# Re-timing of the layer-1 FFN chunks and the softplus(dt) chain in the hand-built slot plan, with removal of semaphores no longer used

A Trainium2 kernel in raw Bass, reviewed for correctness before it was run.

## The reference

~~~python
import numpy as np
import jax
import jax.numpy as jnp
def _softmax(x, axis=-1):
    return jax.nn.softmax(x, axis=axis)
def _gelu(x):
    return jax.nn.gelu(x, approximate=True)
def _silu(x):
    return jax.nn.silu(x)
def _sigmoid(x):
    return jax.nn.sigmoid(x)
def _layernorm(x, axis=-1, eps=1e-05):
    m = jnp.mean(x, axis=axis, keepdims=True)
    v = jnp.var(x, axis=axis, keepdims=True)
    return (x - m) / jnp.sqrt(v + eps)
def _scatter_add(tgt, idx, src, axis=0):
    return tgt.at[idx].add(src)
def _segment_sum(src, seg, n):
    return jax.ops.segment_sum(src, seg, n)
kernel_name = 'mk_prb_d2_jaxref_r8_ee508c'
def setup_inputs(seed: int=0):
    np.random.seed(seed)
    _w = jnp.asarray
    def _L0_attn_setup():
        import jax, jax.numpy as jnp
        import numpy as np
        from jax import lax
        H = 128
        EXPAND = 2
        I = EXPAND * H
        N = 16
        K = 4
        R = 64
        EPS = 1e-06
        B_SZ, L = (2, 128)
        def rmsnorm(x, w):
            v = jnp.mean(x.astype(jnp.float32) ** 2, axis=-1, keepdims=True)
            return w * (x * jax.lax.rsqrt(v + EPS)).astype(x.dtype)
        key = jax.random.key(seed)
        ks = jax.random.split(key, 10)
        s = 0.02
        inp = {'hidden_states': jax.random.normal(ks[0], (B_SZ, L, H), jnp.float32), 'in_proj_w': jax.random.normal(ks[1], (2 * I, H), jnp.float32) * s, 'conv_w': jax.random.normal(ks[2], (I, 1, K), jnp.float32) * s, 'conv_b': jnp.zeros((I,), jnp.float32), 'x_proj_w': jax.random.normal(ks[3], (R + 2 * N, I), jnp.float32) * s, 'dt_proj_w': jax.random.normal(ks[4], (I, R), jnp.float32) * s, 'dt_proj_b': jax.random.normal(ks[5], (I,), jnp.float32) * 0.1, 'dt_ln_w': jnp.ones((R,), jnp.float32), 'b_ln_w': jnp.ones((N,), jnp.float32), 'c_ln_w': jnp.ones((N,), jnp.float32), 'A_log': jnp.log(jnp.broadcast_to(jnp.arange(1, N + 1, dtype=jnp.float32)[None, :], (I, N))), 'D': jnp.ones((I,), jnp.float32), 'out_proj_w': jax.random.normal(ks[6], (H, I), jnp.float32) * s}
        return inp
    _L0_attn_in = _L0_attn_setup()
    def _L0_ffn_setup():
        import jax, jax.numpy as jnp
        import numpy as np
        D_MODEL = 128
        D_FF = 512
        NUM_EXPERTS = 8
        key = jax.random.key(seed)
        ks = jax.random.split(key, 8)
        scale_in = 1.0 / np.sqrt(D_MODEL)
        scale_ff = 1.0 / np.sqrt(D_FF)
        x = jax.random.normal(ks[0], (4, 256, D_MODEL), dtype=jnp.float32)
        gate_w = jax.random.uniform(ks[1], (NUM_EXPERTS, D_MODEL), jnp.float32, -scale_in, scale_in)
        gate_b = jax.random.uniform(ks[2], (NUM_EXPERTS,), jnp.float32, -scale_in, scale_in)
        expert_bias = jnp.zeros((NUM_EXPERTS,), dtype=jnp.float32)
        w1 = jax.random.uniform(ks[3], (NUM_EXPERTS, D_MODEL, D_FF), jnp.float32, -scale_in, scale_in)
        b1 = jax.random.uniform(ks[4], (NUM_EXPERTS, D_FF), jnp.float32, -scale_in, scale_in)
        w2 = jax.random.uniform(ks[5], (NUM_EXPERTS, D_FF, D_MODEL), jnp.float32, -scale_ff, scale_ff)
        b2 = jax.random.uniform(ks[6], (NUM_EXPERTS, D_MODEL), jnp.float32, -scale_ff, scale_ff)
        return {'x': x, 'gate_w': gate_w, 'gate_b': gate_b, 'expert_bias': expert_bias, 'w1': w1, 'b1': b1, 'w2': w2, 'b2': b2}
    _L0_ffn_in = _L0_ffn_setup()
    def _L1_attn_setup():
        import jax, jax.numpy as jnp
        import numpy as np
        import math
        EMBED_DIM = 128
        NUM_HEADS = 16
        HEAD_DIM = EMBED_DIM // NUM_HEADS
        WINDOW_SIZE = 64
        BATCH = 2
        SEQ_LEN = 256
        def _sliding_window_mask(seq_len: int, window_size: int) -> jnp.ndarray:
            i = jnp.arange(seq_len)[:, None]
            j = jnp.arange(seq_len)[None, :]
            allowed = jnp.abs(i - j) <= window_size // 2
            return jnp.where(allowed, 0.0, -jnp.inf).astype(jnp.float32)
        def _split_heads(t):
            b, s, d = t.shape
            return t.reshape(b, s, NUM_HEADS, HEAD_DIM).transpose(0, 2, 1, 3)
        key = jax.random.key(seed)
        ks = jax.random.split(key, 9)
        s = 1.0 / math.sqrt(EMBED_DIM)
        inp = {'x': jax.random.normal(ks[0], (BATCH, SEQ_LEN, EMBED_DIM), dtype=jnp.float32), 'Wq': jax.random.normal(ks[1], (EMBED_DIM, EMBED_DIM), dtype=jnp.float32) * s, 'bq': jnp.zeros((EMBED_DIM,), dtype=jnp.float32), 'Wk': jax.random.normal(ks[2], (EMBED_DIM, EMBED_DIM), dtype=jnp.float32) * s, 'bk': jnp.zeros((EMBED_DIM,), dtype=jnp.float32), 'Wv': jax.random.normal(ks[3], (EMBED_DIM, EMBED_DIM), dtype=jnp.float32) * s, 'bv': jnp.zeros((EMBED_DIM,), dtype=jnp.float32), 'Wo': jax.random.normal(ks[4], (EMBED_DIM, EMBED_DIM), dtype=jnp.float32) * s, 'bo': jnp.zeros((EMBED_DIM,), dtype=jnp.float32)}
        return inp
    _L1_attn_in = _L1_attn_setup()
    def _L1_ffn_setup():
        import jax, jax.numpy as jnp
        import numpy as np
        DIM = 128
        HIDDEN = 384
        SCALE = 1.0 / 127.0
        def _dequant(w_int, dtype):
            return w_int.astype(dtype) * jnp.asarray(SCALE, dtype)
        key = jax.random.key(seed)
        k_x, k_g, k_u, k_d = jax.random.split(key, 4)
        x = jax.random.normal(k_x, (4, 256, DIM), dtype=jnp.float32)
        w_gate = jax.random.randint(k_g, (HIDDEN, DIM), -127, 128, dtype=jnp.int32)
        w_up = jax.random.randint(k_u, (HIDDEN, DIM), -127, 128, dtype=jnp.int32)
        w_down = jax.random.randint(k_d, (DIM, HIDDEN), -127, 128, dtype=jnp.int32)
        return {'x': x, 'w_gate': w_gate, 'w_up': w_up, 'w_down': w_down}
    _L1_ffn_in = _L1_ffn_setup()
    _d = {'L0_attn_hidden_states': _L0_attn_in['hidden_states'], 'L0_attn_in_proj_w': _L0_attn_in['in_proj_w'], 'L0_attn_conv_w': _L0_attn_in['conv_w'], 'L0_attn_conv_b': _L0_attn_in['conv_b'], 'L0_attn_x_proj_w': _L0_attn_in['x_proj_w'], 'L0_attn_dt_proj_w': _L0_attn_in['dt_proj_w'], 'L0_attn_dt_proj_b': _L0_attn_in['dt_proj_b'], 'L0_attn_dt_ln_w': _L0_attn_in['dt_ln_w'], 'L0_attn_b_ln_w': _L0_attn_in['b_ln_w'], 'L0_attn_c_ln_w': _L0_attn_in['c_ln_w'], 'L0_attn_A_log': _L0_attn_in['A_log'], 'L0_attn_D': _L0_attn_in['D'], 'L0_attn_out_proj_w': _L0_attn_in['out_proj_w'], 'L0_ffn_gate_w': _L0_ffn_in['gate_w'], 'L0_ffn_gate_b': _L0_ffn_in['gate_b'], 'L0_ffn_expert_bias': _L0_ffn_in['expert_bias'], 'L0_ffn_w1': _L0_ffn_in['w1'], 'L0_ffn_b1': _L0_ffn_in['b1'], 'L0_ffn_w2': _L0_ffn_in['w2'], 'L0_ffn_b2': _L0_ffn_in['b2'], 'L1_attn_Wq': _L1_attn_in['Wq'], 'L1_attn_bq': _L1_attn_in['bq'], 'L1_attn_Wk': _L1_attn_in['Wk'], 'L1_attn_bk': _L1_attn_in['bk'], 'L1_attn_Wv': _L1_attn_in['Wv'], 'L1_attn_bv': _L1_attn_in['bv'], 'L1_attn_Wo': _L1_attn_in['Wo'], 'L1_attn_bo': _L1_attn_in['bo'], 'L1_ffn_w_gate': _L1_ffn_in['w_gate'], 'L1_ffn_w_up': _L1_ffn_in['w_up'], 'L1_ffn_w_down': _L1_ffn_in['w_down']}
    _x0 = _d['L0_attn_hidden_states']
    _d['L0_attn_hidden_states'] = jax.random.normal(jax.random.fold_in(jax.random.key(seed), 1), (8, 512, 128), dtype=_x0.dtype)
    del _x0
    return _d
def reference(L0_attn_hidden_states, L0_attn_in_proj_w, L0_attn_conv_w, L0_attn_conv_b, L0_attn_x_proj_w, L0_attn_dt_proj_w, L0_attn_dt_proj_b, L0_attn_dt_ln_w, L0_attn_b_ln_w, L0_attn_c_ln_w, L0_attn_A_log, L0_attn_D, L0_attn_out_proj_w, L0_ffn_gate_w, L0_ffn_gate_b, L0_ffn_expert_bias, L0_ffn_w1, L0_ffn_b1, L0_ffn_w2, L0_ffn_b2, L1_attn_Wq, L1_attn_bq, L1_attn_Wk, L1_attn_bk, L1_attn_Wv, L1_attn_bv, L1_attn_Wo, L1_attn_bo, L1_ffn_w_gate, L1_ffn_w_up, L1_ffn_w_down):
    def _L0_attn_ref(hidden_states, in_proj_w, conv_w, conv_b, x_proj_w, dt_proj_w, dt_proj_b, dt_ln_w, b_ln_w, c_ln_w, A_log, D, out_proj_w):
        import jax, jax.numpy as jnp
        import numpy as np
        from jax import lax
        H = 128
        EXPAND = 2
        I = EXPAND * H
        N = 16
        K = 4
        R = 64
        EPS = 1e-06
        B_SZ, L = (2, 128)
        def rmsnorm(x, w):
            v = jnp.mean(x.astype(jnp.float32) ** 2, axis=-1, keepdims=True)
            return w * (x * jax.lax.rsqrt(v + EPS)).astype(x.dtype)
        b, l, _ = hidden_states.shape
        proj = hidden_states @ in_proj_w.T
        hs, gate = (proj[..., :I], proj[..., I:])
        x = jnp.transpose(hs, (0, 2, 1))
        x = lax.conv_general_dilated(x, conv_w, (1,), [(1, 2)], feature_group_count=I, dimension_numbers=('NCH', 'OIH', 'NCH'))
        x = x + conv_b[None, :, None]
        u = jax.nn.silu(jnp.transpose(x, (0, 2, 1)))
        x_dbl = u @ x_proj_w.T
        dt = rmsnorm(x_dbl[..., :R], dt_ln_w)
        Bm = rmsnorm(x_dbl[..., R:R + N], b_ln_w)
        Cm = rmsnorm(x_dbl[..., R + N:], c_ln_w)
        dt = jax.nn.softplus(dt @ dt_proj_w.T + dt_proj_b)
        A = -jnp.exp(A_log)
        dA = jnp.exp(dt[..., None] * A)
        dBu = (dt * u)[..., None] * Bm[:, :, None, :]
        def step(h, inp):
            dA_t, dBu_t = inp
            h = dA_t * h + dBu_t
            return (h, h)
        h0 = jnp.zeros((b, I, N), jnp.float32)
        _, h_seq = lax.scan(step, h0, (jnp.transpose(dA, (1, 0, 2, 3)), jnp.transpose(dBu, (1, 0, 2, 3))))
        y = jnp.einsum('lbin,bln->bli', h_seq, Cm)
        y = y + u * D
        y = y * jax.nn.silu(gate)
        return y @ out_proj_w.T
    def _L0_ffn_ref(x, gate_w, gate_b, expert_bias, w1, b1, w2, b2):
        import jax, jax.numpy as jnp
        import numpy as np
        D_MODEL = 128
        D_FF = 512
        NUM_EXPERTS = 8
        gate_logits = jnp.einsum('bsd,ed->bse', x, gate_w) + gate_b + expert_bias
        top_idx = jnp.argmax(gate_logits, axis=-1)
        out = jnp.zeros_like(x)
        for e in range(NUM_EXPERTS):
            mask = (top_idx == e)[..., None].astype(x.dtype)
            h = jax.nn.relu(jnp.einsum('bsd,df->bsf', x, w1[e]) + b1[e])
            y = jnp.einsum('bsf,fd->bsd', h, w2[e]) + b2[e]
            out = out + mask * y
        return out
    def _L1_attn_ref(x, Wq, bq, Wk, bk, Wv, bv, Wo, bo):
        import jax, jax.numpy as jnp
        import numpy as np
        import math
        EMBED_DIM = 128
        NUM_HEADS = 16
        HEAD_DIM = EMBED_DIM // NUM_HEADS
        WINDOW_SIZE = 64
        BATCH = 2
        SEQ_LEN = 256
        def _sliding_window_mask(seq_len: int, window_size: int) -> jnp.ndarray:
            i = jnp.arange(seq_len)[:, None]
            j = jnp.arange(seq_len)[None, :]
            allowed = jnp.abs(i - j) <= window_size // 2
            return jnp.where(allowed, 0.0, -jnp.inf).astype(jnp.float32)
        def _split_heads(t):
            b, s, d = t.shape
            return t.reshape(b, s, NUM_HEADS, HEAD_DIM).transpose(0, 2, 1, 3)
        b, s, d = x.shape
        q = _split_heads(x @ Wq + bq)
        k = _split_heads(x @ Wk + bk)
        v = _split_heads(x @ Wv + bv)
        scores = jnp.einsum('bhqd,bhkd->bhqk', q, k) / math.sqrt(HEAD_DIM)
        scores = scores + _sliding_window_mask(s, WINDOW_SIZE)
        probs = jax.nn.softmax(scores, axis=-1)
        attn = jnp.einsum('bhqk,bhkd->bhqd', probs, v)
        attn = attn.transpose(0, 2, 1, 3).reshape(b, s, d)
        return attn @ Wo + bo
    def _L1_ffn_ref(x, w_gate, w_up, w_down):
        import jax, jax.numpy as jnp
        import numpy as np
        DIM = 128
        HIDDEN = 384
        SCALE = 1.0 / 127.0
        def _dequant(w_int, dtype):
            return w_int.astype(dtype) * jnp.asarray(SCALE, dtype)
        wg = _dequant(w_gate, x.dtype)
        wu = _dequant(w_up, x.dtype)
        wd = _dequant(w_down, x.dtype)
        gate = jnp.einsum('bsd,hd->bsh', x, wg)
        up = jnp.einsum('bsd,hd->bsh', x, wu)
        h = jax.nn.silu(gate) * up
        return jnp.einsum('bsh,dh->bsd', h, wd)
    x = L0_attn_hidden_states
    xn = _layernorm(x, axis=-1)
    x = x + _L0_attn_ref(xn, L0_attn_in_proj_w, L0_attn_conv_w, L0_attn_conv_b, L0_attn_x_proj_w, L0_attn_dt_proj_w, L0_attn_dt_proj_b, L0_attn_dt_ln_w, L0_attn_b_ln_w, L0_attn_c_ln_w, L0_attn_A_log, L0_attn_D, L0_attn_out_proj_w) + _L0_ffn_ref(xn, L0_ffn_gate_w, L0_ffn_gate_b, L0_ffn_expert_bias, L0_ffn_w1, L0_ffn_b1, L0_ffn_w2, L0_ffn_b2)
    xn = _layernorm(x, axis=-1)
    x = x + _L1_attn_ref(xn, L1_attn_Wq, L1_attn_bq, L1_attn_Wk, L1_attn_bk, L1_attn_Wv, L1_attn_bv, L1_attn_Wo, L1_attn_bo) + _L1_ffn_ref(xn, L1_ffn_w_gate, L1_ffn_w_up, L1_ffn_w_down)
    return x
_drawn_inputs = setup_inputs
def setup_inputs(seed=0):
    import zlib
    import numpy as np
    out = dict(_drawn_inputs(seed))
    spreads = {'L0_attn_conv_b': (0.0, 0.543),
     'L0_attn_dt_ln_w': (1.0, 0.6),
     'L0_attn_b_ln_w': (1.0, 0.6),
     'L0_attn_c_ln_w': (1.0, 0.6),
     'L0_attn_D': (1.0, 0.6),
     'L0_ffn_expert_bias': (0.0, 0.1),
     'L1_attn_bq': (0.0, 0.8),
     'L1_attn_bk': (0.0, 2.0),
     'L1_attn_bv': (0.0, 2.0),
     'L1_attn_bo': (0.0, 2.0)}
    factors = {'L0_attn_in_proj_w': 3.955,
     'L0_attn_conv_w': 8.0,
     'L0_attn_x_proj_w': 7.174,
     'L0_attn_dt_proj_w': 8.0,
     'L0_attn_dt_proj_b': 8.0,
     'L0_attn_A_log': 8.0,
     'L0_attn_out_proj_w': 3.776,
     'L1_attn_Wq': 8.0,
     'L1_attn_Wk': 8.0,
     'L1_attn_Wv': 8.0,
     'L1_attn_Wo': 8.0,
     'L0_ffn_b1': 3.54,
     'L0_ffn_b2': 2.875}
    for name, (base, spread) in spreads.items():
        noise = np.random.default_rng([zlib.crc32(name.encode()), seed]).standard_normal(out[name].shape)
        drawn = base * np.exp(spread * noise) if base else spread * noise
        out[name] = jnp.asarray(drawn.astype(out[name].dtype))
    for name, factor in factors.items():
        out[name] = (out[name] * factor).astype(out[name].dtype)
    return out
~~~

## The kernel before

This version passed the check below.

Parts that the change does not touch are left out, as marked.

~~~python
from contextlib import ExitStack
import numpy as np
import concourse.bass as bass
from concourse import mybir
F32 = mybir.dt.float32
BF16 = mybir.dt.bfloat16
I32 = mybir.dt.int32
U32 = mybir.dt.uint32
ALU = mybir.AluOpType
ACT = mybir.ActivationFunctionType
AX_X = mybir.AxisListType.X
P = 128
B, L, H = 8, 512, 128
NT = L // P
I, N, R, KC = 256, 16, 64, 4
NH = I // P
E, FF = 8, 512
FC = FF // P
HEADS, HD = 16, 8
WIN = 32
GQ = 32
G = L // GQ
KW = GQ + 2 * WIN
RG = 4
HID = 384
HC = HID // P
LN_EPS = 1e-5
RMS_EPS = 1e-6
NEG = -1e30
XW = R + 2 * N
TT = B * NT
MG = 4
NM = -(-(TT + E - 1) // MG) * MG
PACK = {}
_at = 0
for _name, _width in (("in_proj", 2 * I), ("x_proj", NH * XW), ("out_proj", NH * H), ("dt_proj", I),
                      ("wq", H), ("wk", H), ("wv", H), ("wo", H), ("conv_w", NH * KC), ("conv_b", NH),
                      ("dt_b", NH), ("a_log", NH * N), ("d", NH), ("gate_w", E), ("bq", 1), ("bk", 1),
                      ("bv", 1), ("bo", 1), ("b1", E * FC), ("b2", E * H), ("ln_row", XW), ("gate_b", E),
                      ("expert_b", E), ("ident", P), ("sel", 2 * N), ("band", 3 * KW), ("heads", RG),
                      ("expert_no", E), ("rms_n", 3), ("below", P), ("tile_at", NM)):
    PACK[_name] = (_at, _at + _width)
    _at += _width
PACK_W = _at
ROUTE_SLOTS, ROUTE_TILES = 22, 25
SLOTS = 28
ATTN_AT = 10
FFN_AT = {12: 0, 17: 1, 22: 2}
PRE_AT = {0: ["xnT"], 1: ["hs0"], 2: ["hs1"], 3: ["conv0", "zg0"], 4: ["conv1", "sg0"], 5: ["conv2", "zg1"],
          6: ["conv3", "sg1"], 8: ["u"], 9: ["xdbl"], 10: ["ss"], 12: ["xdr"], 13: ["bc"], 15: ["dtT"], 16: ["bcT"],
          17: ["dtp0"], 18: ["drl0", "dtp1"], 19: ["drl1"], 20: ["de"], 21: ["dw"], 22: ["dln"], 23: ["dt"],
          24: ["dtu"], 27: ["start"]}
LAYER1_AT = {2: ["out"], 3: ["outT0", "outT1", "x1c"], 4: ["ln_a"], 5: ["ln_b"], 6: ["q", "k"], 7: ["v0", "v1"],
             8: ["v2", "v3"]}
FINISH_AT = {0: ["attnT"], 1: ["fin"], 2: ["finT0", "finT1"]}
def plan():
    units = []
    for slot in range(SLOTS):
        g = slot - ATTN_AT
        n = -(-4 * slot // 7)
        n = n if 7 * n // 4 == slot and n < N else None
        if 1 <= g <= G:
            units.append(("attn", "exp", g - 1))
        if 3 <= g <= G + 1 and g % 2:
            units.append(("attn", "values", g - 2))
        if 0 <= g < G:
            units.append(("attn", "scores", g))
        if n is not None:
            units.append(("scan", "step", n))
        if 3 <= g <= G + 1 and g % 2:
            units.append(("attn", "averages", g - 2))
        if slot == 0:
            units.append(("attn", "y_end", 0))
        if n is not None:
            units.append(("scan", "sum", n))
        if 0 <= g < G:
            units.append(("attn", "rowmax", g))
        if 1 <= g <= G:
            units.append(("attn", "turn", g - 1))
        for lane, at in (("finish", FINISH_AT), ("attn", LAYER1_AT), ("pre", PRE_AT)):
            for name in at.get(slot, []):
                units.append((lane, name, 0))
        if slot == 10:
            units.append(("scan", "rows", 0))
        if slot in FFN_AT:
            units.append(("attn", "ffn", FFN_AT[slot]))
        if n is not None:
            units.append(("scan", "spread", n))
    return units
PLAN = plan()
L0_USES = [n for lane, n, k in PLAN if lane == "pre" and n in ("xnT", "hs0", "hs1", "zg0", "zg1", "xdbl", "dtT", "bcT",
                                                                "dtp0", "dtp1")]
L1_USES = []
for _lane in ("attn", "finish"):
    for _l, _n, _k in PLAN:
        if _l == _lane:
            L1_USES += {"scores": [f"s{_k}"], "turn": [f"pT{_k}"], "values": [f"o{_k // 2}"],
                        "ffn": [f"gate{_k}", f"up{_k}"], "ln_b": ["xnT"]}.get(
                            _n, [_n] if _n in ("out", "outT0", "outT1", "q", "k", "v0", "v1", "v2", "v3", "attnT",
                                               "fin", "finT0", "finT1") else [])
L1_BANK, _turn = {}, 0
for _key in L1_USES:
    if _key[0] == "o" and _key[1:].isdigit() or _key[:2] == "pT" or _key in ("attnT", "finT1", "outT1", "k", "v2",
                                                                             "gate0", "gate1", "gate2"):
        L1_BANK[_key] = 2
    else:
        L1_BANK[_key], _turn = _turn, 1 - _turn
L1_PER = [list(L1_BANK.values()).count(_k) for _k in range(3)]
L1_NO = {_key: sum(L1_BANK[_q] == L1_BANK[_key] for _q in L1_USES[:_i]) for _i, _key in enumerate(L1_USES)}
L0_N, L1_N = len(L0_USES), len(L1_USES)
assert L0_N == 10 and L1_N == 60
def program(nc, hidden, pack, w1_d, w2_d, ffn_d, xn_d, xs_d, ys_d, out):
    ctx = ExitStack()
    with ctx:
        def sb(name, shape, dt=F32):
            return ctx.enter_context(nc.sbuf_tensor(name, shape, dt))
        def bank(name):
            return ctx.enter_context(nc.psum_tensor(name, [P, 512], F32))
        def sem(name):
            return ctx.enter_context(nc.semaphore(name))
        pk = sb("pk", [P, PACK_W])
        def pc(name, rows=P):
            a, z = PACK[name]
            return pk[0:rows, a:z]
        w1 = sb("w1", [P, E, FF])
        w2 = sb("w2", [P, E, FC, H])
        ffn = sb("ffn", [P, 3, HID])
        identb = sb("identb", [P, P], BF16)
        selb = sb("selb", [3 * 2 * N, 2 * N, P], BF16)
        bandb = sb("bandb", [P, 3, RG, KW], BF16)
        belowb = sb("belowb", [P, P], BF16)
        onesb = sb("onesb", [P, P], BF16)
        neg_a = sb("neg_a", [P, NH, N])
        exp_a = sb("exp_a", [P, NH * N])
        diag_d = sb("diag_d", [P, NH, P])
        gate_row = sb("gate_row", [P, E])
        bq_s = sb("bq_s", [P, 1])
        half_c = sb("half_c", [P, NH * (KC + 1)])
        minus_half = sb("minus_half", [P, 16])
        one = sb("one", [P, 1])
        tick = sb("tick", [P, 1])
        x_in = sb("x_in", [P, NT, H])
        x_res = sb("x_res", [P, NT, H])
        tick_p = sb("tick_p", [P, 1])
        stats = sb("stats", [P, 2 * NT, 6])
        mv = sb("mv", [P, 2 * NT, 2])
        var_e = sb("var_e", [P, 2 * NT])
        rstd = sb("rstd", [P, 2 * NT])
        xnT = sb("xnT", [P, L])
        hs = sb("hs", [P, NH, L + KC])
        u = sb("u", [P, NH, L])
        xsq = sb("xsq", [P, NT, XW])
        ss = sb("ss", [P, NT, 3])
        ms = sb("ms", [P, NT, 3])
        rr = sb("rr", [P, NT, 3])
        xdr = sb("xdr", [P, NT, XW])
        xdn = sb("xdn", [P, NT, XW])
        bc3 = sb("bc3", [P, NT, 3, 2 * N], BF16)
        bc_r1 = sb("bc_r1", [P, NT, 2 * N])
        bc_r2 = sb("bc_r2", [P, NT, 2 * N])
        dtT = sb("dtT", [R, L])
        bcT = [sb(f"bcT{k}", [3 * 2 * N, L], BF16) for k in range(2)]
        dc = sb("dc", [P, NH, L])
        old1 = w1[:].rearrange("p e f -> p (e f)").rearrange("p (k h t) -> p k h t", k=4, h=NH)
        old2 = w2[:].rearrange("p e c d -> p (e c d)").rearrange("p (k h t) -> p k h t", k=4, h=NH)
        z, th, tg = [old1[:, 0, :, :], old1[:, 1, :, :]], old1[:, 2, :, :], old1[:, 3, :, :]
        dt0 = sb("dt", [P, NH, L])
        dtu0 = sb("dtu", [P, NH, L])
        sg0 = sb("sg", [P, NH, L])
        dt, dtu, sg = [dt0[:], old2[:, 0, :, :]], [dtu0[:], old2[:, 1, :, :]], [sg0[:], old2[:, 2, :, :]]
        drl = old2[:, 3, :, :]
        dab, de, dw, dln = z[0], z[1], th, tg
        yg = dtu
        dA = [sb(f"dA{k}", [P, NH, L]) for k in range(2)]
        dBu = sb("dBu", [P, NH, L])
        hst = [sb(f"hst{k}", [P, NH, L]) for k in range(2)]
        cb = [sb(f"cb{k}", [P, L]) for k in range(2)]
        hc = [sb(f"hc{k}", [P, NH, L]) for k in range(2)]
        logits = dBu[:, 0, 0:TT * E].rearrange("p (t e) -> p t e", e=E)
        leq = dBu[:, 0, TT * E:2 * TT * E].rearrange("p (t e) -> p t e", e=E)
        lcand = dBu[:, 1, 0:TT * E].rearrange("p (t e) -> p t e", e=E)
        lmax = sb("lmax", [P, TT])
        onehot = sb("onehot", [P, TT, E], BF16)
        ones_t = sb("ones_t", [P, TT * E])
        tot = dA[0][:, 0, 0:TT * E].rearrange("p (e t) -> p e t", e=E)
        upto = dA[0][:, 1, 0:TT * E].rearrange("p (e t) -> p e t", e=E)
        slot_e = dA[1][:, 0, 0:TT * E].rearrange("p (e t) -> p e t", e=E)
        tile_cmp = dA[1][:, 1, 0:NM * E].rearrange("p (t e) -> p t e", e=E)
        cnt = sb("cnt", [P, E])
        cnt_i = sb("cnt_i", [P, E], I32)
        padded = sb("padded", [P, E])
        pad_end = sb("pad_end", [P, E])
        off = sb("off", [P, E])
        slot_f = sb("slot_f", [P, TT])
        slot_u = sb("slot_u", [P, TT], U32)
        slot_b = sb("slot_b", [P, NT], U32)
        tile_f = sb("tile_f", [P, NM])
        tile_e = sb("tile_e", [P, NM], I32)
        xa = [hst[k][:, 0, :].rearrange("p (j d) -> p j d", d=H) for k in range(2)]
        xna = [hc[k][:, 0, :].rearrange("p (j d) -> p j d", d=H) for k in range(2)]
        xaT = [dtu0[:, k, :] for k in range(2)]
        xg = [hc[0][:, k, :].rearrange("p (j d) -> p j d", d=H) for k in range(2)]
        xgT = hc[1][:, 0, :]
        h_sb = [hst[0][:, k, :] for k in range(2)]
        h_T = [hst[1][:, k, :] for k in range(2)]
        xall = [x[:].rearrange("p h (j d) -> p (h j) d", d=H) for x in hst + hc]
        ys = [dt0[:, k, :].rearrange("p (j d) -> p j d", d=H) for k in range(2)]
        outT = sb("outT", [P, L])
        x1r = sb("x1r", [P, NT, H])
        stats1 = sb("stats1", [P, NT, 6])
        mv1 = sb("mv1", [P, NT, 2])
        var1 = sb("var1", [P, NT])
        rstd1 = sb("rstd1", [P, NT])
        xn1 = sb("xn1", [P, NT, H])
        xn1T = sb("xn1T", [P, L + 2 * WIN])
        qT = sb("qT", [P, L])
        qbd = sb("qbd", [P, G, RG, GQ])
        kT = sb("kT", [P, RG, L + 2 * WIN])
        vw = sb("vw", [KW, G, RG, HD * 4 + 1])
        nmax = sb("nmax", [P, G, RG])
        pexp = [sb(f"pexp{k}", [P, RG, KW]) for k in range(2)]
        pT = [sb(f"pT{k}", [KW, RG * P]) for k in range(4)]
        rden = sb("rden", [P, 2, RG])
        attn = sb("attn", [GQ, G, RG, 4, HD])
        fth = sb("fth", [P, L])
        fsg = sb("fsg", [P, L])
        fh = sb("fh", [P, HC, L])
        ffn_i = fh[:, :, 0:HID].bitcast(I32)
        attnT, finT = fsg, fth
        y_out = sb("y_out", [P, NT, H])
        work = [bank("work0"), bank("work1")]
        work1 = bank("work1_l1")
        b_bank = bank("b_bank")
        c_bank = bank("c_bank")
        y_bank = [bank("y_bank0"), bank("y_bank1")]
        more = bank("more")
        bank0 = work[0]
        bank1 = [work[1], work1, more]
        gates2d = more[:, 0:TT * E]
        gates_bank = gates2d.rearrange("p (t e) -> p t e", e=E)
        rank2d, tot_bank = y_bank[0][:, 0:TT * E], y_bank[1][:, 0:TT * E]
        rank_bank = rank2d
        h_bank, t_bank, y_moe = [b_bank, c_bank], y_bank, more[:]
        s_pack, s_w1, s_w2, s_ffn = sem("pack_in"), sem("w1_in"), sem("w2_in"), sem("ffn_in")
        s_const = sem("const_ready")
        s_constp = sem("constp_ready")
        s_expa = sem("expa_ready")
        s_xin, s_xres, s_out = sem("x_in_landed"), sem("x_res_landed"), sem("out_stored")
        s_full0 = sem("work_full")
        s_free0 = sem("bank0_free")
        s_full1 = sem("work_l1_full")
        s_free1 = [sem(f"bank1_{k}_free") for k in range(3)]
        s_xa = [sem("xa0_in"), sem("xa1_in")]
        s_xast = [sem("xn0_stored"), sem("xn1_stored")]
        s_astat, s_arstd, s_axn = sem("a_stats"), sem("a_rstd"), sem("a_xn_ready")
        s_axT, s_axTc, s_agate = sem("a_xT_full"), sem("a_xT_copied"), sem("a_gates_done")
        s_route = sem("route_steps")
        s_count = sem("counts_full")
        s_xall = sem("xn_all_in")
        s_zero = sem("slots_zeroed")
        s_scat = sem("tokens_scattered")
        s_xg = [sem("xg0_in"), sem("xg1_in")]
        s_xgT, s_xgTc = sem("xgT_full"), sem("xgT_copied")
        s_mh, s_mhc = sem("expert_h_full"), sem("expert_h_copied")
        s_mt, s_mr = sem("expert_hT_full"), sem("expert_relu_ready")
        s_mdn, s_myc = sem("expert_y_full"), sem("expert_y_ready")
        s_yst = [sem("ys0_stored"), sem("ys1_stored")]
        s_slot = sem("slots_of_sequence")
        s_moe = sem("expert_rows_in")
        s_stat = sem("stats_ready")
        s_rstd = sem("rstd_ready")
        s_xn = sem("xn_ready")
        s_xnT = sem("xnT_ready")
        s_conv = sem("conv_steps")
        s_th = sem("tanh_ready")
        s_u = sem("u_ready")
        s_tg = sem("gate_tanh_ready")
        s_sg = sem("gate_silu_ready")
        s_xsq = sem("xsq_ready")
        s_ss = sem("ss_ready")
        s_rr = sem("rr_ready")
        s_xdr = sem("xdr_ready")
        s_bc3 = sem("bc_steps")
        s_dtT = sem("dtT_ready")
        s_bcT = sem("bcT_ready")
        s_dab = sem("dt_abs_ready")
        s_de = sem("dt_exp_ready")
        s_drl = sem("dt_relu_ready")
        s_dw = sem("dt_w_ready")
        s_dc = sem("dt_c_ready")
        s_dln = sem("dt_ln_ready")
        s_dt = sem("dt_ready")
        s_dtu = sem("dtu_ready")
        s_bb, s_cc = sem("b_bank_full"), sem("c_bank_full")
        s_dA, s_dBu, s_h, s_cb, s_hc = sem("dA_ready"), sem("dBu_ready"), sem("h_ready"), sem("cb_ready"), sem("hc_ready")
        s_ys = sem("y_summed")
        s_yg = sem("yg_ready")
        s_outT = sem("outT_ready")
        s_x1c = sem("x1_copied")
        s_stat1, s_rstd1, s_xn1 = sem("stats1_ready"), sem("rstd1_ready"), sem("xn1_ready")
        s_xn1T, s_q, s_qbd, s_k, s_v = sem("xn1T_ready"), sem("q_ready"), sem("qbd_ready"), sem("k_ready"), sem("v_ready")
        s_nmax, s_pexp, s_pT = sem("nmax_ready"), sem("pexp_ready"), sem("pT_ready")
        s_pv = sem("pv_done")
        s_rden, s_attn, s_attnT = sem("rden_ready"), sem("attn_ready"), sem("attnT_ready")
        s_fth, s_fsg, s_fh = sem("ffn_tanh_ready"), sem("ffn_silu_ready"), sem("ffn_h_ready")
        block = ctx.enter_context(nc.Block())
        def seq(dram, b):
            if isinstance(b, int):
                return dram[b, :, :].rearrange("(j p) d -> p j d", p=P)
            return dram[bass.ds(b, 1), :, :].rearrange("o (j p) d -> p (o j) d", p=P)
        def tiles(dram, i):
            if isinstance(i, int):
                return dram[i, :, :, :].rearrange("j p d -> p j d")
            return dram[bass.ds(i, 1), :, :, :].rearrange("o j p d -> p (o j) d")
        def full0(eng, b, key):
            eng.wait_ge(s_full0, b * L0_N + L0_USES.index(key) + 1)
        def take0(eng, b, key):
            before(eng, s_free0, b * L0_N + L0_USES.index(key))
        def done0(eng, b, key):
            eng.wait_ge(s_free0, b * L0_N + L0_USES.index(key) + 1)
        def w1k(key):
            return bank1[L1_BANK[key]]
        def free1(key):
            return s_free1[L1_BANK[key]]
        def full1(eng, b, key):
            eng.wait_ge(s_full1, b * L1_N + L1_USES.index(key) + 1)
        def take1(eng, b, key):
            before(eng, free1(key), b * L1_PER[L1_BANK[key]] + L1_NO[key])
        def done1(eng, b, key):
            before(eng, free1(key), b * L1_PER[L1_BANK[key]] + L1_NO[key] + 1)
        def take1_after(eng, b, key, *read):
            counts = [None, None, None]
            counts[L1_BANK[key]] = L1_NO[key]
            for k in read:
                counts[L1_BANK[k]] = max(counts[L1_BANK[k]] or 0, L1_NO[k] + 1)
            for k in range(3):
                if counts[k] is not None:
                    before(eng, s_free1[k], b * L1_PER[k] + counts[k])
        def before(eng, s, n):
            if isinstance(n, int) and n <= 0:
                return
            eng.wait_ge(s, n)
        def iterations(eng, body):
            body(-1, 1)
            body(0, 0)
            body(1, 1)
            with eng.Fori(1, B // 2 - 1) as i:
                body(i * 2, 0)
                body(i * 2 + 1, 1)
            for it in range(B - 2, B + 2):
                body(it, it % 2)
        def units(it):
            for lane, name, k in PLAN:
                b = it + {"pre": 1, "scan": 0, "attn": -1, "finish": -2}[lane]
                if not isinstance(b, int) or 0 <= b < B:
                    yield name, k, b
        @block.sync
        def _(sp):
            sp.dma_start(pk[:], pack).then_inc(s_pack, 16)
            def first_pass(i, first):
                for k in range(2):
                    if not first:
                        sp.wait_ge(s_axn, (2 * i + k - 1) * NT)
                    sp.dma_start(xa[k], seq(hidden, 2 * i + k)).then_inc(s_xa[k], 16)
                for k in range(2):
                    sp.wait_ge(s_axn, (2 * i + k + 1) * NT)
                    sp.dma_start(seq(xn_d, 2 * i + k), xna[k]).then_inc(s_xast[k], 16)
            first_pass(0, True)
            sp.dma_start(w1[:], w1_d).then_inc(s_w1, 16)
            sp.dma_start(w2[:], w2_d).then_inc(s_w2, 16)
            sp.dma_start(ffn_i, ffn_d).then_inc(s_ffn, 16)
            with sp.Fori(1, B // 2) as i:
                first_pass(i, False)
            sp.wait_ge(s_scat, 16 * TT)
            for k in range(2):
                sp.dma_start(xg[k], tiles(xs_d, k)).then_inc(s_xg[k], 16)
            def rounds(i, last):
                for k in range(2):
                    if not last:
                        sp.wait_ge(s_xgT, 2 * i + k + 1)
                        sp.dma_start(xg[k], tiles(xs_d, 2 * i + k + 2)).then_inc(s_xg[k], 16)
                    sp.wait_ge(s_myc, (2 * i + k + 1) * MG)
                    sp.dma_start(tiles(ys_d, 2 * i + k), ys[k]).then_inc(s_yst[k], 16)
            with sp.Fori(0, NM // MG // 2 - 1) as i:
                rounds(i, False)
            rounds(NM // MG // 2 - 1, True)
            sp.wait_ge(s_xast[0], 16 * B // 2)
            sp.wait_ge(s_xast[1], 16 * B // 2)
            sp.dma_start(x_in[:], seq(xn_d, 0)).then_inc(s_xin, 16)
            def body(it, par):
                for name, k, b in units(it):
                    if name == "xnT" and (not isinstance(b, int) or b + 1 < B):
                        full0(sp, b, "xnT")
                        sp.dma_start(x_in[:], seq(xn_d, b + 1)).then_inc(s_xin, 16)
                    if name == "finT1":
                        done1(sp, b, "finT0")
                        done1(sp, b, "finT1")
                        sp.dma_start(seq(out, b), y_out[:]).then_inc(s_out, 16)
                    if name == "rows":
                        before(sp, s_x1c, b)
                        sp.dma_start(x_res[:], seq(hidden, b)).then_inc(s_xres, 16)
            iterations(sp, body)
            sp.wait_ge(s_out, 16 * B)
        @block.vector
        def _(dve):
            v = nc.vector
            v.memset(minus_half[:], -0.5).then_inc(s_const, 1)
            v.memset(one[:], 1.0).then_inc(s_const, 1)
            v.memset(hs[:], 0.0).then_inc(s_const, 1)
            v.memset(xn1T[:], 0.0).then_inc(s_const, 1)
            v.memset(kT[:], 0.0).then_inc(s_const, 1)
            v.memset(vw[:], 1.0).then_inc(s_const, 1)
            dve.wait_ge(s_pack, 16)
            a = PACK["conv_w"][0]
            v.tensor_scalar(half_c[:], pk[:, a:a + NH * (KC + 1)], 0.5, None, ALU.mult).then_inc(s_const, 1)
            a = PACK["in_proj"][0]
            v.tensor_scalar(pk[:, a + I:a + 2 * I], pk[:, a + I:a + 2 * I], 0.5, None, ALU.mult).then_inc(s_const, 1)
            v.tensor_copy(identb[:], pc("ident")).then_inc(s_const, 1)
            v.tensor_copy(selb[:], pc("sel", 96).unsqueeze(2).to_broadcast([96, 2 * N, P])).then_inc(s_const, 1)
            v.tensor_copy(bandb[:], pc("band").rearrange("p (v k) -> p v k", v=3).unsqueeze(2)
                          .to_broadcast([P, 3, RG, KW])).then_inc(s_const, 1)
            v.tensor_copy(belowb[:], pc("below")).then_inc(s_const, 1)
            v.memset(onesb[:], 1.0).then_inc(s_const, 1)
            v.memset(ones_t[:], 1.0).then_inc(s_const, 1)
            for h in range(NH):
                v.tensor_scalar(diag_d[:, h, :], pc("ident"), pc("d")[:, h:h + 1], None, ALU.mult).then_inc(s_const, 1)
            v.tensor_tensor(gate_row[:], pc("gate_b"), pc("expert_b"), ALU.add).then_inc(s_const, 1)
            v.tensor_scalar(bq_s[:], pc("bq"), float(HD) ** -0.5, None, ALU.mult).then_inc(s_const, 1)
            dve.wait_ge(s_expa, 1)
            v.tensor_scalar(neg_a[:], exp_a[:].rearrange("p (h n) -> p h n", h=NH), -1.0, None, ALU.mult).then_inc(s_const, 1)
            dve.wait_ge(s_const, 19)
            def first_pass(i, first):
                for k in range(2):
                    dve.wait_ge(s_xa[k], 16 * i + 16)
                    for j in range(NT):
                        v.bn_stats(stats[:, k * NT + j, :], xa[k][:, j, :]).then_inc(s_astat, 1)
                    dve.wait_ge(s_astat, i * 18 + k * 9 + 4)
                    v.memset(tick[:], 0.0)
                    for j in range(NT):
                        v.bn_aggr(mv[:, k * NT + j, :], stats[:, k * NT + j, :]).then_inc(s_astat, 1)
                    dve.wait_ge(s_astat, i * 18 + k * 9 + 8)
                    v.tensor_scalar(var_e[:, k * NT:k * NT + NT], mv[:, k * NT:k * NT + NT, 1], LN_EPS, None,
                                    ALU.add).then_inc(s_astat, 1)
                for k in range(2):
                    dve.wait_ge(s_arstd, 2 * i + k + 1)
                    if not first:
                        dve.wait_ge(s_xast[k], 16 * i)
                        dve.wait_ge(s_axT, 2 * i + k - 1)
                    for j in range(NT):
                        n = k * NT + j
                        v.tensor_scalar(xna[k][:, j, :], xa[k][:, j, :], mv[:, n, 0:1], rstd[:, n:n + 1],
                                        ALU.subtract, ALU.mult).then_inc(s_axn, 1)
            first_pass(0, True)
            with dve.Fori(1, B // 2) as i:
                first_pass(i, False)
            step = [0]
            def routed(ins):
                step[0] += 1
                ins.then_inc(s_route, 1)
                dve.wait_ge(s_route, step[0])
            dve.wait_ge(s_agate, B)
            dve.wait_ge(s_zero, 16)
            routed(v.tensor_tensor(logits, gates_bank, gate_row[:].unsqueeze(1).to_broadcast([P, TT, E]), ALU.add))
            routed(v.tensor_reduce(lmax[:], logits, AX_X, ALU.max))
            routed(v.tensor_tensor(leq, logits, lmax[:].unsqueeze(2).to_broadcast([P, TT, E]), ALU.is_equal))
            routed(v.scalar_tensor_tensor(lcand, leq, -100.0, pc("expert_no").unsqueeze(1).to_broadcast([P, TT, E]),
                                          ALU.mult, ALU.add))
            routed(v.tensor_reduce(lmax[:], lcand, AX_X, ALU.min))
            routed(v.tensor_tensor(onehot[:], lcand, lmax[:].unsqueeze(2).to_broadcast([P, TT, E]), ALU.is_equal))
            dve.wait_ge(s_count, 1)
            routed(v.tensor_copy(tot, tot_bank.rearrange("p (t e) -> p e t", e=E)))
            routed(v.tensor_tensor_scan(upto.rearrange("p e t -> p (e t)"), ones_t[:],
                                        tot.rearrange("p e t -> p (e t)"), 0.0, ALU.mult, ALU.add))
            routed(v.tensor_reduce(cnt[:], tot, AX_X, ALU.add))
            routed(v.tensor_scalar(cnt_i[:], cnt[:], float(P - 1), None, ALU.add))
# ... lines 476 to 519 left out
            def step(n, b, par):
# ... lines 521 to 523 left out
                before(dve, s_h, b * N + n)
                v.tensor_tensor(dBu[:], dtu[par], b_bank[:].unsqueeze(1).to_broadcast([P, NH, L]),
                                ALU.mult).then_inc(s_dBu, 1)
                dve.wait_ge(s_dBu, b * N + n + 1)
# ... lines 528 to 546 left out
            def pre(name, b, par):
# ... lines 548 to 570 left out
                elif name == "xdr":
# ... lines 572 to 574 left out
                    for k, (a, w) in enumerate(((0, R), (R, N), (R + N, N))):
                        last = v.tensor_tensor(xdr[:, :, a:a + w], xd[:, :, a:a + w],
                                               rr[:, :, k:k + 1].to_broadcast([P, NT, w]), ALU.mult)
                        last.then_inc(s_free0 if k == 2 else s_xdr, 1)
                elif name in ("drl0", "drl1"):
                    h = int(name[3:])
                    dve.wait_ge(s_dab, b * NH + h + 1)
                    v.tensor_scalar(drl[:, h, :], bank0[:], pc("dt_b")[:, h:h + 1], 0.0,
                                    ALU.add, ALU.max).then_inc(s_free0, 1)
                elif name == "dw":
                    dve.wait_ge(s_de, b + 1)
                    v.tensor_scalar(dw, de, 1.0, None, ALU.add).then_inc(s_dw, 1)
                    dve.wait_ge(s_dw, b + 1)
                    v.scalar_tensor_tensor(dc[:], dw, -1.0, de, ALU.add, ALU.subtract).then_inc(s_dc, 1)
                elif name == "dt":
                    dve.wait_ge(s_dc, b * 2 + 1)
                    dve.wait_ge(s_dln, b + 1)
                    v.tensor_tensor(dc[:], dln, dc[:], ALU.subtract).then_inc(s_dc, 1)
                    dve.wait_ge(s_dc, b * 2 + 2)
                    done0(dve, b, "dtp1")
                    v.tensor_tensor(dt[par], dc[:], drl, ALU.add).then_inc(s_dt, 1)
                elif name == "dtu":
                    dve.wait_ge(s_dt, b + 1)
                    dve.wait_ge(s_u, b * NH + NH)
                    if not isinstance(b, int) or b >= 2:
                        full1(dve, b - 2, "out")
                    v.tensor_tensor(dtu[par], dt[par], u[:], ALU.mult).then_inc(s_dtu, 1)
            def layer1(name, k, b, par):
                if name == "y_end":
# ... lines 604 to 628 left out
                elif name == "rowmax":
# ... lines 630 to 632 left out
                    v.tensor_reduce(nmax[:, k, :], w1k(f"s{k}")[:, 0:RG * KW].rearrange("p (r k) -> p r k", r=RG),
                                    AX_X, ALU.max, negate=True).then_inc(s_nmax, 1)
                elif name == "averages":
                    key = f"o{k // 2}"
# ... lines 637 to 641 left out
                    o = w1k(key)[:, 0:2 * RG * 33].rearrange("p (c r d) -> p c r d", c=2, r=RG)
                    v.reciprocal(rden[:], o[:, :, :, 32]).then_inc(s_rden, 1)
                    dve.wait_ge(s_rden, b * (G // 2) + k // 2 + 1)
                    for j in range(4):
                        q = slice(32 * j, 32 * j + 32)
                        last = v.tensor_tensor(attn[:, k - 1:k + 1, :, j, :], o[q, :, :, HD * j:HD * j + HD],
                                               rden[q, :, :].unsqueeze(3).to_broadcast([32, 2, RG, HD]), ALU.mult)
                        last.then_inc(free1(key) if j == 3 else s_attn, 1)
                elif name == "ffn":
                    dve.wait_ge(s_fth, b * HC + k + 1)
                    v.scalar_tensor_tensor(fsg[:], fth[:], 1.0, w1k(f"gate{k}")[:], ALU.add,
                                           ALU.mult).then_inc(free1(f"gate{k}"), 1)
# ... lines 654 to 676 left out
        def _(act):
# ... lines 678 to 716 left out
            def decays(n, b, par):
# ... lines 718 to 720 left out
                for h in range(NH):
                    s.activation(dA[n % 2][:, h, 1:L], dt[par][:, h, 1:L], ACT.Exp,
                                 scale=neg_a[:, h, n:n + 1]).then_inc(s_dA, 1)
            def pre(name, b, par):
# ... lines 725 to 749 left out
                elif name == "bcT":
                    full0(act, b, name)
                    before(act, s_cc, (b - 1) * N)
                    s.copy(bcT[par][:], bank0[0:96, :].bitcast(BF16)[:, 0:L]).then_inc(s_free0, 1)
                elif name in ("dtp0", "dtp1"):
                    h = int(name[3:])
                    full0(act, b, name)
                    s.activation(dab[:, h, :], bank0[:], ACT.Abs, bias=pc("dt_b")[:, h:h + 1]).then_inc(s_dab, 1)
                elif name == "de":
                    act.wait_ge(s_dab, b * NH + NH)
                    act.wait_ge(s_u, b * NH + NH)
                    s.activation(de, dab, ACT.Exp, scale=-1.0).then_inc(s_de, 1)
                elif name == "dln":
                    act.wait_ge(s_dw, b + 1)
                    s.activation(dln, dw, ACT.Ln).then_inc(s_dln, 1)
                elif name == "start":
                    decays(0, b, par)
                    copy_c(0, b)
            def layer1(name, k, b):
# ... lines 769 to 778 left out
                elif name == "q":
                    full1(act, b, name)
                    before(act, s_qbd, b)
                    s.activation(qT[:], w1k(name)[:], ACT.Identity, bias=bq_s[:],
                                 scale=float(HD) ** -0.5).then_inc(free1(name), 1)
# ... lines 784 to 794 left out
                elif name == "exp":
                    act.wait_ge(s_nmax, b * G + k + 1)
                    before(act, s_full1, b * L1_N + L1_USES.index(f"pT{k - 2}") + 1 if k >= 2 else
                           (b - 1) * L1_N + L1_USES.index(f"pT{G - 2 + k}") + 1)
# ... lines 799 to 805 left out
                elif name == "ffn":
                    full1(act, b, f"gate{k}")
                    s.activation(fth[:], w1k(f"gate{k}")[:], ACT.Tanh).then_inc(s_fth, 1)
                elif name == "attnT":
                    full1(act, b, name)
# ... lines 811 to 827 left out
        def _(pool):
# ... lines 829 to 886 left out
            def body(it, par):
                for name, k, b in units(it):
# ... lines 889 to 901 left out
                    elif name == "q":
                        done1(pool, b, "q")
                        g_.tensor_tensor(qbd[:], qT[:].rearrange("p (g q) -> p g q", q=GQ).unsqueeze(2)
                                         .to_broadcast([P, G, RG, GQ]),
                                         pc("heads").unsqueeze(1).unsqueeze(3).to_broadcast([P, G, RG, GQ]),
                                         ALU.mult).then_inc(s_qbd, 1)
            iterations(pool, body)
        @block.tensor
        def _(pe):
# ... lines 911 to 1004 left out
            def pre(name, b, par):
# ... lines 1006 to 1030 left out
                elif name == "bcT":
# ... lines 1032 to 1036 left out
                    last.then_inc(s_full0, 1)
                elif name in ("dtp0", "dtp1"):
                    h = int(name[3:])
                    take0(pe, b, name)
# ... lines 1041 to 1044 left out
            def layer1(name, k, b, par):
# ... lines 1046 to 1079 left out
                elif name == "scores":
                    key = f"s{k}"
                    if k == 0:
                        pe.wait_ge(s_qbd, b + 1)
                        done1(pe, b, "k")
                    take1(pe, b, key)
# ... lines 1086 to 1135 left out
def kernel(**inputs):
# ... lines 1137 to 1150 left out
    parts = {
# ... lines 1152 to 1161 left out
        "ident": np.eye(P, dtype=f), "sel": rows(np.tile(np.eye(2 * N, dtype=f), (3, 1))),
# ... lines 1163 to 1176 left out
    args = [nc.dram_tensor(n, m.shape, mybir.dt.from_np(m.dtype), kind="ExternalInput").ap() for n, m in arrays.items()]
    out = nc.dram_tensor("out", (B, L, H), F32, kind="ExternalOutput").ap()
    xn_d = nc.dram_tensor("xn_d", (B, L, H), F32, kind="Internal").ap()
    xs_d = nc.dram_tensor("xs_d", (NM // MG, MG, P, H), F32, kind="Internal").ap()
    ys_d = nc.dram_tensor("ys_d", (NM // MG, MG, P, H), F32, kind="Internal").ap()
# ... lines 1182 to 1185 left out
~~~

## The change

The kernel overlaps four stages of different sequences by emitting every engine's instructions from one shared 28-slot plan. This version places FFN chunks 1 and 2 in slots 16 and 20, where no scan step falls. It also spreads the dt chain (`dtp0` to `dtu`) over slots 18 to 26, so that work is levelled across slots. Semaphores no longer used, most of them because the bank "full" and "free" counters already play their role, are dropped.

~~~diff
--- before.py
+++ after.py
@@ -44,13 +44,13 @@
 PACK_W = _at
 ROUTE_SLOTS, ROUTE_TILES = 22, 25
 SLOTS = 28
 ATTN_AT = 10
-FFN_AT = {12: 0, 17: 1, 22: 2}
+FFN_AT = {12: 0, 16: 1, 20: 2}
 PRE_AT = {0: ["xnT"], 1: ["hs0"], 2: ["hs1"], 3: ["conv0", "zg0"], 4: ["conv1", "sg0"], 5: ["conv2", "zg1"],
           6: ["conv3", "sg1"], 8: ["u"], 9: ["xdbl"], 10: ["ss"], 12: ["xdr"], 13: ["bc"], 15: ["dtT"], 16: ["bcT"],
-          17: ["dtp0"], 18: ["drl0", "dtp1"], 19: ["drl1"], 20: ["de"], 21: ["dw"], 22: ["dln"], 23: ["dt"],
-          24: ["dtu"], 27: ["start"]}
+          18: ["dtp0"], 19: ["drl0", "dtp1"], 21: ["drl1"], 22: ["de"], 23: ["dw"], 24: ["dln"], 25: ["dt"],
+          26: ["dtu"], 27: ["start"]}
 LAYER1_AT = {2: ["out"], 3: ["outT0", "outT1", "x1c"], 4: ["ln_a"], 5: ["ln_b"], 6: ["q", "k"], 7: ["v0", "v1"],
              8: ["v2", "v3"]}
 FINISH_AT = {0: ["attnT"], 1: ["fin"], 2: ["finT0", "finT1"]}
 def plan():
@@ -266,27 +266,19 @@
         s_mdn, s_myc = sem("expert_y_full"), sem("expert_y_ready")
         s_yst = [sem("ys0_stored"), sem("ys1_stored")]
         s_slot = sem("slots_of_sequence")
         s_moe = sem("expert_rows_in")
-        s_stat = sem("stats_ready")
-        s_rstd = sem("rstd_ready")
-        s_xn = sem("xn_ready")
-        s_xnT = sem("xnT_ready")
         s_conv = sem("conv_steps")
         s_th = sem("tanh_ready")
         s_u = sem("u_ready")
         s_tg = sem("gate_tanh_ready")
-        s_sg = sem("gate_silu_ready")
         s_xsq = sem("xsq_ready")
         s_ss = sem("ss_ready")
         s_rr = sem("rr_ready")
         s_xdr = sem("xdr_ready")
         s_bc3 = sem("bc_steps")
-        s_dtT = sem("dtT_ready")
-        s_bcT = sem("bcT_ready")
         s_dab = sem("dt_abs_ready")
         s_de = sem("dt_exp_ready")
-        s_drl = sem("dt_relu_ready")
         s_dw = sem("dt_w_ready")
         s_dc = sem("dt_c_ready")
         s_dln = sem("dt_ln_ready")
         s_dt = sem("dt_ready")
@@ -294,16 +286,12 @@
         s_bb, s_cc = sem("b_bank_full"), sem("c_bank_full")
         s_dA, s_dBu, s_h, s_cb, s_hc = sem("dA_ready"), sem("dBu_ready"), sem("h_ready"), sem("cb_ready"), sem("hc_ready")
         s_ys = sem("y_summed")
         s_yg = sem("yg_ready")
-        s_outT = sem("outT_ready")
         s_x1c = sem("x1_copied")
         s_stat1, s_rstd1, s_xn1 = sem("stats1_ready"), sem("rstd1_ready"), sem("xn1_ready")
-        s_xn1T, s_q, s_qbd, s_k, s_v = sem("xn1T_ready"), sem("q_ready"), sem("qbd_ready"), sem("k_ready"), sem("v_ready")
-        s_nmax, s_pexp, s_pT = sem("nmax_ready"), sem("pexp_ready"), sem("pT_ready")
-        s_pv = sem("pv_done")
-        s_rden, s_attn, s_attnT = sem("rden_ready"), sem("attn_ready"), sem("attnT_ready")
-        s_fth, s_fsg, s_fh = sem("ffn_tanh_ready"), sem("ffn_silu_ready"), sem("ffn_h_ready")
+        s_qbd = sem("qbd_ready")
+        s_nmax, s_rden, s_attn, s_fth = sem("nmax_ready"), sem("rden_ready"), sem("attn_ready"), sem("ffn_tanh_ready")
         block = ctx.enter_context(nc.Block())
         def seq(dram, b):
             if isinstance(b, int):
                 return dram[b, :, :].rearrange("(j p) d -> p j d", p=P)
~~~

## The check

The check is the build for the chip, then a run in the instruction-level simulator with its race detector on. The run must end, and the outputs must be finite and agree with the reference within bounds. The ways it can end:

A. it passes
B. a data race: two accesses to the same memory (SBUF, PSUM or DRAM) that nothing orders, a PSUM bank conflict among them
C. a semaphore race: a wait that different increments can meet, or an increment or clear that is not ordered with a wait and can change what the wait sees
D. deadlock or hang: instructions wait on each other for ever, whether the build finds the cycle, the simulator stops, or the run times out
E. NaN or inf turns up in an output or on the way
F. wrong values: finite, but they differ from the reference by more than the check allows
G. a read of memory that was never written or still holds another tile's data, or an access out of bounds
H. the build refuses the kernel: no space, an operand or instruction that the hardware rules do not allow, or a check of the builder such as low-precision accumulation
I. the chip stops the program with an error

## The review, before the run

**What actually changes.** All engines draw from `PLAN`, so moving a unit moves it on every engine together. The relative order of the pre units is unchanged, so `L0_USES` is the same list. The order of `L1_USES` does change, and with it the bank assignment, so that needs a recount.

**Layer-1 banks.** From slot 16 the alternating keys fall as s6→0, up1→1, s7→0, s8→1, s9→0, s10→1, up2→0, s11→1, s12→0, s13→1, s14→0, s15→1.
- Bank 0 holds out, xnT, v0, v3, s1, up0, s4, s6, s7, s9, up2, s12, s14, fin, which is 14.
- Bank 1 holds outT0, q, v1, s0, s2, s3, s5, up1, s8, s10, s11, s13, s15, finT0, which is 14.
- Bank 2 holds 32. The total is 60, so the assert holds, and `L1_PER` is as before.
- Banks are addressed through `w1k(key)` and `free1(key)`, or in `take1_after` through `s_free1` indexed from `L1_BANK`, in all visible layer-1 code, so up1's move from bank 0 to bank 1 follows automatically.

**Same-bank neighbours.** s6 and s7 now share bank 0 in slots 16 and 17. PE's s7 waits for s6 to be freed. The exp of s6 stands first in slot 17, before scores 7, and depends only on rowmax 6 in slot 16 and on pT4. s10 and s11 behave the same way. The old plan already did this with s2 and s3.

**Bank 2.** The order is pT5, gate1, o2, pT6, and later pT9, gate2, o4. Each wait points back in the plan: o2 needs gate1 freed by DVE's `fsg` op, which needs ACT's tanh, which needs PE's gate1. This is the pattern of pT1, gate0, o0 at slots 12 and 13, which is unchanged.

**fth, fsg, fh.**
- Tanh for gate k+1 overwrites `fth` only after `full1`. PE wrote that gate only after gate k was freed by the op that reads `fth`.
- `fsg` is reused after the up read. PE sees up1 freed when it takes s8 (slot 18), before gate2 (slot 20).
- up2 is seen freed when PE takes s12, long before attnT overwrites `fsg`. `fin` comes later still.
- These orders use only the attn lane, so they also hold in the drain iterations without scan or pre.

**dt chain.**
- `drl0` and `dtp1` share slot 19 in the right order: DVE frees bank0, then PE takes it. `drl1` at 21 waits `s_dab`, and ACT's second Abs is in slot 19.
- de 22, dw 23, dln 24, dt 25, dtu 26 and start 27 each wait on an earlier slot.
- `dt[par]` and `dtu[par]` belong to the other parity from the running scan. `dtu` still carries `full1(dve, b - 2, "out")`, which is in slot 2 of the same iteration.
- The aliases `dab`, `de`, `dw`, `dln` on `z`, `th`, `tg` keep their order. Conv starts at slot 3 of the next iteration.

**Lost implicit ordering.** `dtu` used to precede scan step 15 (slot 26) and now follows it. Step 15's own `s_dBu` wait therefore no longer covers the DVE read-after-write into the next step 0. The Trainium skill's VectorE page says same-engine order alone does not protect such a read. Iteration -1, however, runs pre units only, with nothing between `dtu` and step 0. The earlier version passed there, so step 0 must have its own wait. The same argument covers `start`.

**Removed semaphores.** None of the removed names occurs in the visible engine code. `s_attn`, `s_xdr`, `s_rden`, `s_nmax`, `s_fth` and `s_qbd` are still used and are kept. Most of the removed ones match hand-offs now done by `s_free0`, `s_free1` or `s_full1`; `s_stat`, `s_rstd` and `s_xn` match `s_astat`, `s_arstd` and `s_axn` of the first pass. A forgotten use in the omitted lines would stop the build with a name error.

**Semaphore counts.** Increments on each free counter come from ACT and DVE but are serialised by PE's takes, and each bank use frees once.

**Numerics and shapes.** Untouched.

**Least trust.** The omitted lines: a surviving use of a removed name, or a hand-off that relied on the old slot order.

Chances: A 90%, B 3%, C 1%, D 2%, E 0.5%, F 0.5%, G 0.5%, H 2%, I 0.5%.

Forecast: A

## The result

The version passed the check.

## Which parts matter

Each of these was run through the same check:

- the change without its part at lines 270 to 273 (from `s_stat = sem("stats_ready")`) of the kernel before: passed the check
- the change without its part at lines 284 to 288 (from `s_dtT = sem("dtT_ready")`) of the kernel before: passed the check
- the change without its part at lines 298 to 305 (from `s_outT = sem("outT_ready")`) of the kernel before: passed the check

## Why

All five engines read one `PLAN`, so moving a unit moves it in every engine's program at once. What had to survive is the chain of waits behind each move.

**Banks of layer 1.** `L1_USES` changes order, so `L1_BANK`, `L1_PER` and `L1_NO` are computed anew. Counted out, bank 0 holds 14 uses, bank 1 holds 14 and bank 2 holds 32, as before; the sum is the 60 that `assert L0_N == 10 and L1_N == 60` wants. `up1` moves from bank 0 to bank 1 and `s7` from bank 1 to bank 0.

In the visible layer-1 code a bank is found through `w1k(key)` and its counter through `free1(key)`, or in `take1_after` through `s_free1` indexed from `L1_BANK`, so address and count move together. Bank 0 left written out by hand as the address for `up1` would have let PE write a bank whose previous user it never waited for.

**Scores 6 and 7 share bank 0.** PE writes `s6` in slot 16 and takes the bank for `s7` in slot 17. `take1(pe, b, key)` holds PE until `s6` is freed. The exp of `s6` is ACT's first unit in slot 17, and its visible waits are on `rowmax` 6 (slot 16) and `pT4` (slot 15). The old plan had the same shape with `s2` and `s3`.

**Gates in bank 2.** The order is `pT5`, `gate1`, `o2`, `pT6`. DVE frees the gate in its `ffn` unit after `dve.wait_ge(s_fth, b * HC + k + 1)`, and ACT raises that count after the tanh. The waits shown point back in plan order or stay within the unit, and the run ended, so no cycle formed.

**The dt chain.** The order `dtp0, drl0, dtp1, drl1, de, dw, dln, dt, dtu, start` is unchanged, so `L0_USES` and the bank0 counts are unchanged. `drl0` frees bank0, and PE takes it for `dtp1`. Swapping `drl0` and `drl1` would deadlock. DVE would reach `drl1` first, the waiter, with `drl0`, the holder of bank0, behind it. `drl1` waits for the second `s_dab`, which needs PE's `dtp1`, which needs bank0 freed by `drl0`.

**`dtu` after scan step 15.** Scan steps fall in slots 0, 1, 3, 5, 7, 8, 10, 12, 14, 15, 17, 19, 21, 22, 24 and 26. `dtu` was in slot 24, ahead of step 15; in slot 26 it comes after it. The next sequence's step 0 reads `dtu[par]` on the same engine. The Trainium skill's page on VectorE says queue order alone does not protect a Vector read of what the previous Vector op wrote.

Iteration -1 emits only the pre lane, whose order did not change. There `dtu` already stood directly before step 0 on DVE, and the earlier version passed. Step 0 is therefore most likely ordered after `dtu` by a wait that does not rest on step 15, in the lines left out. The buffer is also safe against the running scan, because `dt[par]` and `dtu[par]` belong to the other parity.

**Removed semaphores.** Nineteen names go. The three runs that put back lines 270 to 273, 284 to 288 and 298 to 305 passed, and so did the full change. Those declarations are therefore neither needed nor harmful. The removal of `s_sg` was not reversed by itself in any run.

**Not settled.** No run isolates the moved slots with all declarations kept, and no timing is shown, so whether the new slots are faster is open. The exact wait in step 0 is inferred, not read.

## On a chip

No run on a chip is shown. The Trainium skill's PSUM page says that two engines on the same bank and quadrant at once raise an error while the program runs on, possibly with wrong data. The pass with the race detector supports the new bank assignment, but it measures neither the chip's timing nor the gain the new slots aim at.

## The review in hindsight

The forecast was right. Two steps decided it. The first was recounting `L1_USES` into banks (14, 14, 32) instead of trusting that only times had moved, then checking the neighbours this created, such as `s6` and `s7` in bank 0.

The second was noticing, among the orders that reverse, one that had covered a hand-off: "`dtu` used to precede scan step 15 (slot 26) and now follows it." The review closed this with "Iteration -1, however, runs pre units only", a trip whose instruction order is the same before and after, so the earlier pass already vouched for the bare hand-off. That is good evidence for a wait that cannot be read, though not proof of it.

The removed semaphores were rightly treated as a build question: a surviving use would be a name error. The pass shows there is none in the code that the build ran, and the three runs with declarations restored passed too. No run contradicts a step of the review.

## What to carry to other kernels

When a kernel's schedule is generated from a table, recompute what the table derives: bank assignment, uses per bank and position counts. Then look for the pairs whose order on one engine actually reverses. For each reversed pair, ask which hand-off the old order covered, and find a wait that stands without the old neighbour; a prologue or drain trip that already ran the hand-off bare, in a version that passed, is evidence for such a wait, not a substitute for reading it. On VectorE a read of what the preceding Vector op wrote needs a wait even within the one queue.
